# A change to a kernel

A Trainium2 kernel in raw Bass. Each change is traced through the code before it is run; then its result is given, and at the end why.

## The inputs

From the reference program:

~~~python
kernel_name = 'mk_adj_resnorm_d1_adj_r2_04b736'
_drawn_inputs = setup_inputs
def setup_inputs(seed: int=0):
    np.random.seed(seed)
    _w = jnp.asarray
    def _rec_inputs():
        import jax
        import jax.numpy as jnp
        _gk = jax.random.key(seed)
        x = 7.22e-05 + 1 * jax.random.normal(jax.random.fold_in(_gk, 1), (16, 512, 256), jnp.float32)
        _w = (1.0 + jnp.arange(512, dtype=jnp.float32)) ** (-0.5)
        _w = _w / _w.mean()
        _pij = jnp.clip(0.00390625 * _w[:, None] * _w[None, :], 0.0, 1.0)
        _a = jax.random.uniform(jax.random.fold_in(_gk, 2), (512, 512)) < _pij
        _a = jnp.logical_or(_a, jnp.swapaxes(_a, -1, -2))
        _a = jnp.logical_or(_a, jnp.eye(512, dtype=bool))
        _af = _a.astype(jnp.float32)
        _af = _af * jax.random.uniform(jax.random.fold_in(_gk, 3), (512, 512), jnp.float32, 0.05, 0.00390622)
        adj = _af
        return (x, adj)
    x, adj = _rec_inputs()
    def _L0_gnn_setup():
        import jax, jax.numpy as jnp
        import numpy as np
        B, N, D, T = (64, 128, 256, 3)
        def _lin(v, W, b):
            return jnp.einsum('...i,oi->...o', v, W) + b
        key = jax.random.key(seed)
        ks = jax.random.split(key, 12)
        s2 = 1.0 / np.sqrt(2 * D)
        s1 = 1.0 / np.sqrt(D)
        return {'x': jax.random.normal(ks[0], (B, N, D), jnp.float32), 'in_mat': jax.random.uniform(ks[1], (N, N), jnp.float32) / N, 'out_mat': jax.random.uniform(ks[2], (N, N), jnp.float32) / N, 'w3_w': jax.random.normal(ks[3], (D, 2 * D), jnp.float32) * s2, 'w3_b': jnp.zeros((D,), jnp.float32), 'u3_w': jax.random.normal(ks[4], (D, D), jnp.float32) * s1, 'u3_b': jnp.zeros((D,), jnp.float32), 'w4_w': jax.random.normal(ks[5], (D, 2 * D), jnp.float32) * s2, 'w4_b': jnp.zeros((D,), jnp.float32), 'w5_w': jax.random.normal(ks[6], (D, 2 * D), jnp.float32) * s2, 'w5_b': jnp.zeros((D,), jnp.float32), 'u5_w': jax.random.normal(ks[7], (D, D), jnp.float32) * s1, 'u5_b': jnp.zeros((D,), jnp.float32)}
    _L0_gnn_all = _L0_gnn_setup()
    _L0_gnn_in = {k: v for k, v in _L0_gnn_all.items() if k in ('w3_w', 'w3_b', 'u3_w', 'u3_b', 'w4_w', 'w4_b', 'w5_w', 'w5_b', 'u5_w', 'u5_b')}
    del _L0_gnn_all
    return {'x': x, 'adj': adj, 'L0_gnn_w3_w': _L0_gnn_in['w3_w'], 'L0_gnn_w3_b': _L0_gnn_in['w3_b'], 'L0_gnn_u3_w': _L0_gnn_in['u3_w'], 'L0_gnn_u3_b': _L0_gnn_in['u3_b'], 'L0_gnn_w4_w': _L0_gnn_in['w4_w'], 'L0_gnn_w4_b': _L0_gnn_in['w4_b'], 'L0_gnn_w5_w': _L0_gnn_in['w5_w'], 'L0_gnn_w5_b': _L0_gnn_in['w5_b'], 'L0_gnn_u5_w': _L0_gnn_in['u5_w'], 'L0_gnn_u5_b': _L0_gnn_in['u5_b']}
def setup_inputs(seed=0):
    import zlib
    import numpy as np
    out = dict(_drawn_inputs(seed))
    spreads = {'L0_gnn_w3_b': (0.0, 0.462),
     'L0_gnn_u3_b': (0.0, 0.409),
     'L0_gnn_w4_b': (0.0, 0.8),
     'L0_gnn_w5_b': (0.0, 0.1),
     'L0_gnn_u5_b': (0.0, 0.1)}
    factors = {'L0_gnn_w3_w': 3.969, 'L0_gnn_w4_w': 8.0}
    for name, (base, spread) in spreads.items():
        noise = np.random.default_rng([zlib.crc32(name.encode()), seed]).standard_normal(out[name].shape)
        drawn = base * np.exp(spread * noise) if base else spread * noise
        out[name] = jnp.asarray(drawn.astype(out[name].dtype))
    for name, factor in factors.items():
        out[name] = (out[name] * factor).astype(out[name].dtype)
    return out
~~~

## The kernel

This version passes the check below. Parts that the changes do not touch are left out, as marked.

~~~python
from contextlib import ExitStack
import concourse.bass as bass
from concourse import mybir
def gated_graph_steps_kernel(nc: bass.Bass, x, adj, w3_w, w3_b, u3_w, u3_b, w4_w, w4_b,
                             w5_w, w5_b, u5_w, u5_b, out):
    F32 = mybir.dt.float32
    F32R = mybir.dt.float32r
    ALU = mybir.AluOpType
    ACT = mybir.ActivationFunctionType
    P = 128
    B, N, D = x.shape
    STEPS = 3
    SLOTS = 2
    PAIRS = B // SLOTS
    UNITS = STEPS * SLOTS
    NT = N // P
    DT = D // P
    HALVES = 2
    EPS = 1e-5
    WARM_UPS = 9
    LAST_STEP = UNITS - SLOTS
    NORMALISED_IN = (1, 2)
    QUAD = 32
    QUADS = P // QUAD
    MOVES = QUADS
    assert NT == QUADS and DT == HALVES and N == 512 and PAIRS >= 3
    def half(p, k, j):
        return 2 * UNITS * p + (2 * k + j + 1)
    def part(p, s, j):
        return 2 * SLOTS * p + (2 * s + j + 1)
    def once(p, s):
        return SLOTS * p + (s + 1)
    def summed(p, s, t):
        return SLOTS * NT * p + (NT * s + t + 1)
    def stored(p):
        return 16 * (p + 1)
    def moved(p, k):
        return 16 * MOVES * STEPS * p + 16 * MOVES * (k // SLOTS + 1)
    def x_moved(p):
        return 16 * MOVES * (p + 1)
    ctx = ExitStack()
    with ctx:
        def sb(name, shape, dt=F32):
            return ctx.enter_context(nc.sbuf_tensor(name, shape, dt))
        def sem(name):
            return ctx.enter_context(nc.semaphore(name))
        WEIGHTS = ("u3", "w4", "w3", "w5", "u5")
        BIASES = ("w3", "w4", "w5", "u3", "u5")
        ROW = 2048
        RESERVED = 16512
        def pair_of(name, shape, dt):
            return [sb(f"{name}{s}", shape, dt) for s in range(SLOTS)]
        sb("to_row", [P, (-RESERVED % ROW) // 4])
        adjT_hi = sb("adjT_hi", [P, NT, N], F32R)
        adjT_lo = sb("adjT_lo", [P, NT, N], F32R)
        wT_hi = {w: sb(f"{w}T_hi", [P, DT, D], F32R) for w in WEIGHTS}
        wT_lo = {w: sb(f"{w}T_lo", [P, DT, D], F32R) for w in WEIGHTS}
        nat_hi = pair_of("nat_hi", [P, NT * D], F32R)
        nat_lo = pair_of("nat_lo", [P, NT * D], F32R)
        hT_hi = pair_of("hT_hi", [P, DT, N], F32R)
        hT_lo = pair_of("hT_lo", [P, DT, N], F32R)
# ... lines 62 to 65 left out
        ident = sb("ident", [P, P])
# ... lines 67 to 75 left out
        x_in = pair_of("x_in", [P, NT, D], F32)
# ... lines 77 to 81 left out
        hT = pair_of("hT", [P, DT, N], F32)
# ... lines 83 to 98 left out
        w_nat = {**w_sum, "u3": w_in["u3"], "u5": w_in["u5"]}
        banks = [ctx.enter_context(nc.psum_tensor(f"bank{i}", [P, N], F32)) for i in range(8)]
        row_bank, a_bank, gate_bank, v_bank = banks[0:2], banks[2:4], banks[4:6], banks[6:8]
        CHUNKS = 2
        WIDE = N // CHUNKS
        CHUNK_TILES = NT // CHUNKS
        chunk_bank = [v_bank, a_bank]
        tile_bank = row_bank + gate_bank
        PREP = [("adj", 0, 4), ("adj", 1, 5), ("adj", 2, 6), ("adj", 3, 7),
                ("u3", 0, 4), ("w4", 0, 5), ("u5", 0, 2), ("w3", 0, 6), ("w5", 0, 7)]
        SPLIT = {what: q + 1 for q, (what, i, bank) in enumerate(PREP)}
        x_loaded = [sem(f"x_loaded{s}") for s in range(SLOTS)]
        x_mixed_loaded = [sem(f"x_mixed_loaded{s}") for s in range(SLOTS)]
        x_kept = [sem(f"x_kept{s}") for s in range(SLOTS)]
        hT_moved = [sem(f"hT_moved{s}") for s in range(SLOTS)]
        nat_moved = [sem(f"nat_moved{s}") for s in range(SLOTS)]
        xT_moved = [sem(f"xT_moved{s}") for s in range(SLOTS)]
        y_stored = [sem(f"y_stored{s}") for s in range(SLOTS)]
        adj_loaded = [sem(f"adj_loaded{j}") for j in range(HALVES)]
        w_loaded = {w: sem(f"{w}_loaded") for w in WEIGHTS}
        bias_loaded = sem("bias_loaded")
        prep_done = sem("prep_done")
        x_transposed = sem("x_transposed")
        r_done = sem("r_done")
        z_done = sem("z_done")
        v_done = sem("v_done")
        last_v_done = sem("last_v_done")
        a_done = sem("a_done")
# ... lines 127 to 136 left out
        h_hi_ready = sem("h_hi_ready")
        nat_hi_ready = sem("nat_hi_ready")
# ... lines 139 to 141 left out
        first_hT_ready = sem("first_hT_ready")
# ... lines 143 to 151 left out
        h_lo_ready = sem("h_lo_ready")
        nat_lo_ready = sem("nat_lo_ready")
        a_lo_ready = sem("a_lo_ready")
# ... lines 155 to 168 left out
        scratch_ready = sem("scratch_ready")
# ... lines 170 to 174 left out
        x_rows = x.rearrange("b (t p) d -> b p t d", p=P)
        x_mixed_rows = x.rearrange("b (p t) d -> b p t d", p=P)
        out_rows = out.rearrange("b (t p) d -> b p t d", p=P)
        HALF = NT * D // HALVES
        def flat_half(t, j):
            return t[:, j * HALF:(j + 1) * HALF]
        def by_quads(t, j):
            return t[:, :].rearrange("p (c a i) -> p a c i", a=QUADS, i=QUAD)[:, 2 * j:2 * j + 2]
        def nat_half(t, j):
            return t[:, :].rearrange("p (a c i) -> p a c i", a=QUADS, i=QUAD)[:, 2 * j:2 * j + 2]
        def residual_rows(s, t):
            h_rows = nat[s][:, :].rearrange("p (a t d i) -> p t d a i", a=QUADS, t=NT, d=DT)
            x_row, y_row = (n[s][:, t, :].rearrange("p (d a i) -> p d a i", d=DT, a=QUADS)
                            for n in (x_res, y))
            return y_row, h_rows[:, t], x_row
        def last_row(s, t):
            h_row = nat[s][:, :].rearrange("p (a t x) -> p t a x", a=QUADS, t=NT)[:, t]
            parts = nat[s][:, :].rearrange("p (a t d i) -> p t d a i", a=QUADS, t=NT, d=DT)[:, t]
            return h_row, parts, y[s][:, t, :].rearrange("p (d a i) -> p d a i", d=DT, a=QUADS)
        def last_tile(t):
            return tile_bank[t][:, 0:D]
        def flat(t):
            return t[:, :, :].rearrange("p t d -> p (t d)")
        block = ctx.enter_context(nc.Block())
        @block.sync
        def _(sp):
            def move_h(p, k, quads=range(QUADS)):
                s = k % SLOTS
                sp.wait_ge(h_blocks_ready, half(p, k, 1))
                for a in quads:
                    sp.dma_start(nat[s][:, a * D:(a + 1) * D],
                                 h_blocks[s][a * QUAD:(a + 1) * QUAD, :].rearrange("j (b x) -> j b x", b=QUADS)
                                 ).then_inc(nat_moved[s], 16)
            def move_x(p, s):
                sp.wait_ge(x_blocks_ready, part(p, s, 1))
                for q in range(QUADS):
                    sp.dma_start(hT[s][:, :, q * P:(q + 1) * P],
                                 x_blocks[s][q * QUAD:(q + 1) * QUAD, :].rearrange("i (a d n) -> i a d n",
                                                                                  a=QUADS, d=DT)
                                 ).then_inc(hT_moved[s], 16)
            adj_rows = adj.rearrange("(t p) m -> p t m", p=P)
            columns = N // HALVES
            sp.dma_start(adj_in[:, :, 0:columns], adj_rows[:, :, 0:columns]).then_inc(adj_loaded[0], 16)
            sp.dma_start(x_in[0][:, :, :], x_rows[0]).then_inc(x_loaded[0], 16)
            sp.dma_start(adj_in[:, :, columns:N], adj_rows[:, :, columns:N]).then_inc(adj_loaded[1], 16)
            for w, src in (("u3", u3_w), ("w4", w4_w), ("w3", w3_w), ("w5", w5_w), ("u5", u5_w)):
                sp.dma_start(w_in[w][:, :, :], src.rearrange("(t p) i -> p t i", p=P)).then_inc(w_loaded[w], 16)
            sp.dma_start(x_in[1][:, :, :], x_rows[1]).then_inc(x_loaded[1], 16)
            sp.dma_start(x_mixed[1][:, :, :], x_mixed_rows[1]).then_inc(x_mixed_loaded[1], 16)
            move_x(0, 1)
            def move_last_x(p, s):
                sp.wait_ge(x_blocks_ready, part(p, 1, 1))
                for q in range(QUADS):
                    sp.dma_start(xT[s][:, :, q * P:(q + 1) * P],
                                 x_blocks[s][q * QUAD:(q + 1) * QUAD, :].rearrange("i (a d n) -> i a d n",
                                                                                  a=QUADS, d=DT)
                                 ).then_inc(xT_moved[s], 16)
            def store(p, s):
                sp.wait_ge(y_ready, once(p, s))
                sp.dma_start(out_rows[SLOTS * p + s], y[s][:, :, :]).then_inc(y_stored[s], 16)
            def pair(p, first, last):
                for k in range(UNITS - 1 if last else UNITS):
                    move_h(p, k, range(QUADS // 2) if last and k == LAST_STEP else range(QUADS))
                    if k < SLOTS and last:
                        move_last_x(p, k)
                    if k == 0 and not last:
                        if not first:
                            sp.wait_ge(y_summed, summed(p - 1, 1, NT - 1))
                        for s in range(SLOTS):
                            sp.wait_ge(x_loaded[s], 16 * p + 16)
                            sp.dma_start(x_res[s][:, :, :], x_in[s][:, :, :]).then_inc(x_kept[s], 16)
                    if k >= LAST_STEP and not last:
                        move_x(p + 1, k % SLOTS)
                    if k < LAST_STEP and not last:
                        if k == 0:
                            sp.wait_ge(nat_lo_ready, half(p, 1, 1))
                            sp.wait_ge(x_blocks_ready, part(p, 1, 1))
                            for s in range(SLOTS):
                                sp.wait_ge(x_kept[s], 16 * p + 16)
                        s = k % SLOTS
                        row = SLOTS * p + (SLOTS + s)
                        if k < SLOTS:
                            sp.dma_start(x_mixed[s][:, :, :], x_mixed_rows[row]).then_inc(x_mixed_loaded[s], 16)
                        else:
                            sp.dma_start(x_in[s][:, :, :], x_rows[row]).then_inc(x_loaded[s], 16)
                    if k in NORMALISED_IN and not first:
                        store(p - 1, NORMALISED_IN.index(k))
# ... lines 262 to 264 left out
            pair(PAIRS - 1, False, True)
            sp.wait_ge(last_y0_ready, NT)
            sp.dma_start(out_rows[B - 2], y[0][:, :, :]).then_inc(y_stored[0], 16)
            for c in range(CHUNKS):
                t = c * CHUNK_TILES
                sp.wait_ge(last_y_ready, c + 1)
                sp.dma_start(out_rows[B - 1][:, t, :], y[1][:, t, :]).then_inc(y_stored[1], 16)
            sp.wait_ge(y_stored[0], stored(PAIRS))
            sp.wait_ge(y_stored[1], stored(PAIRS) + 16 * (NT - 1))
        @block.gpsimd
        def _(pool):
            nc.gpsimd.memset(table_scratch[:, :], 0.0).then_inc(scratch_ready, 1)
            pool.sem_inc(x_mixed_loaded[0], 16)
            pool.sem_inc(x_blocks_ready, HALVES)
# ... lines 279 to 291 left out
            def inverse_deviation(p, s):
                pool.wait_ge(var_ready, once(p, s))
                nc.gpsimd.tensor_tensor(rstd[s][:, :], var_eps[s][:, :], minus_half[:, :],
                                        ALU.pow).then_inc(rstd_ready, 1)
# ... lines 296 to 305 left out
        def _(pe):
            def product(out, w_hi, w_lo, m_hi, m_lo, first, last, onto=False):
                nc.tensor.matmul(out, w_hi, m_hi, start=first, stop=False, skip_group_check=onto)
                nc.tensor.matmul(out, w_hi, m_lo, start=False, stop=False, skip_group_check=onto)
                return nc.tensor.matmul(out, w_lo, m_hi, start=False, stop=last, skip_group_check=onto)
            def weigh(bank, w, j, m_hi, m_lo, first=True, last=True, onto=False):
                for d in range(DT):
                    cols = slice(j * P, (j + 1) * P)
                    done = product(bank[:, :], wT_hi[w][:, d, cols], wT_lo[w][:, d, cols], m_hi[:, d, :], m_lo[:, d, :],
                                   first and d == 0, last and d == DT - 1, onto)
                return done
            def weigh_chunk(c, w, j, m_hi, m_lo, first, last):
                columns = slice(c * WIDE, (c + 1) * WIDE)
                out = chunk_bank[c][j][:, 0:WIDE]
                for d in range(DT):
                    cols = slice(j * P, (j + 1) * P)
                    done = product(out, wT_hi[w][:, d, cols], wT_lo[w][:, d, cols], m_hi[:, d, columns],
                                   m_lo[:, d, columns], first and d == 0, last and d == DT - 1)
                return done
            def last_candidate(p):
                k = UNITS - 1
                pe.wait_ge(v_ready, half(p, k - 1, 1))
                for c in range(CHUNKS):
                    for j in range(HALVES):
                        weigh_chunk(c, "w5", j, aT_hi, aT_lo, True, False)
                    if c == 0:
                        pe.wait_ge(rh_lo_ready, half(p, k, 1))
                    for j in range(HALVES):
                        weigh_chunk(c, "u5", j, rh_hi, rh_lo, False, True).then_inc(last_v_done, 1)
            def last_rows(p):
                pe.wait_ge(z_ready, half(p, UNITS - 1, 1))
                for c in range(CHUNKS):
                    for j in range(HALVES):
                        pe.wait_ge(last_h_ready, HALVES * c + j + 1)
                        for t in range(c * CHUNK_TILES, (c + 1) * CHUNK_TILES):
                            done = nc.tensor.transpose(last_tile(t)[:, j * P:(j + 1) * P],
                                                       hT[1][:, j, t * P:(t + 1) * P], ident[:, :])
                            if j == 1:
                                done.then_inc(last_transposed, 1)
            def first_rows(n, t, j):
                return n[0][:, t * D + j * P:t * D + (j + 1) * P]
            def first_high(t):
                pe.wait_ge(prep_hi, t + 1)
                pe.wait_ge(nat_hi_ready, half(0, 0, t // (NT // HALVES)))
                for j in range(HALVES):
                    nc.tensor.matmul(a_bank[j][:, :], first_rows(nat_hi, t, j), adjT_hi[:, t, :],
                                     start=t == 0, stop=False)
            def first_low(t, j):
                pe.wait_ge(prep_lo, t + 1)
                nc.tensor.matmul(a_bank[j][:, :], first_rows(nat_hi, t, j), adjT_lo[:, t, :],
                                 start=False, stop=False)
                pe.wait_ge(nat_lo_ready, half(0, 0, t // (NT // HALVES)))
                return nc.tensor.matmul(a_bank[j][:, :], first_rows(nat_lo, t, j), adjT_hi[:, t, :],
                                        start=False, stop=t == NT - 1)
            def adjacency(p, k, j):
                s = k % SLOTS
                for t in range(NT):
                    if j == 0 and t == 0:
                        pe.wait_ge(nat_lo_ready, half(p, k, 1))
                    hi, lo = (n[s][:, t * D + j * P:t * D + (j + 1) * P] for n in (nat_hi, nat_lo))
                    done = product(a_bank[j][:, :], hi, lo, adjT_hi[:, t, :], adjT_lo[:, t, :], t == 0, t == NT - 1)
                done.then_inc(a_done, 1)
            def prepare(q):
                what, i, bank = PREP[q]
                if what == "adj":
                    tiles = [adj_in[:, t, i * P:(i + 1) * P] for t in range(NT)]
                else:
                    tiles = [w_nat[what][:, t, d * P:(d + 1) * P] for d in range(DT) for t in range(DT)]
                for n, tile in enumerate(tiles):
                    done = nc.tensor.transpose(banks[bank][:, n * P:(n + 1) * P], tile, ident[:, :])
                done.then_inc(prep_done, 1)
            pe.wait_ge(warm_ready, 1)
            for _ in range(WARM_UPS):
                nc.tensor.matmul(v_bank[0][:, 0:P], warm[:, :], warm[:, :])
            pe.wait_ge(ident_ready, 1)
            pe.wait_ge(adj_loaded[0], 16)
            for q in range(NT // HALVES):
                prepare(q)
            pe.wait_ge(x_loaded[0], 16)
            for j in range(HALVES):
                for t in range(NT):
                    done = nc.tensor.transpose(row_bank[j][:, t * P:(t + 1) * P],
                                               x_in[0][:, t, j * P:(j + 1) * P], ident[:, :])
                done.then_inc(x_transposed, 1)
            for t in range(NT // HALVES):
                first_high(t)
            for j in range(HALVES):
                first_low(0, j)
            pe.wait_ge(adj_loaded[1], 16)
            for q in range(NT // HALVES, NT):
                prepare(q)
            for j in range(HALVES):
                first_low(1, j)
            for t in range(NT // HALVES, NT):
                first_high(t)
            for j in range(HALVES):
                for t in range(NT // HALVES, NT):
                    done = first_low(t, j)
                done.then_inc(a_done, 1)
            for q in range(NT, len(PREP)):
                w = PREP[q][0]
                if w in w_sum:
                    pe.wait_ge(w_added, 1 + list(w_sum).index(w))
                else:
                    pe.wait_ge(w_loaded[w], 16)
                if w == "u5":
                    pe.wait_ge(a_lo_ready, half(0, 0, 0))
                prepare(q)
            pe.wait_ge(prep_lo, SPLIT["u3"])
            def pair(p, last):
                for k in range(UNITS):
                    s = k % SLOTS
                    pe.wait_ge(h_lo_ready, half(p, k, 1))
                    if k > 0:
                        pe.wait_ge(z_ready, half(p, k - 1, 1))
                    for j in range(HALVES):
                        if k == 0 and j == 1:
                            pe.wait_ge(prep_lo, SPLIT["w4"])
                        weigh(gate_bank[j], "u3", j, hT_hi[s], hT_lo[s], last=False)
                    pe.wait_ge(a_lo_ready, half(p, k, 1))
                    for j in range(HALVES):
                        weigh(gate_bank[j], "w4", j, aT_hi, aT_lo, first=False).then_inc(r_done, 1)
                    if k == 0:
                        pe.wait_ge(prep_lo, len(PREP))
                    for j in range(HALVES):
                        pe.wait_ge(r_ready, half(p, k, j))
                        weigh(gate_bank[j], "w3", j, aT_hi, aT_lo, first=False, onto=True).then_inc(z_done, 1)
                    if last and k == UNITS - 1:
                        last_candidate(p)
                        continue
                    if k > 0:
                        pe.wait_ge(v_ready, half(p, k - 1, 1))
                    for j in range(HALVES):
                        weigh(v_bank[j], "w5", j, aT_hi, aT_lo, last=False)
                    pe.wait_ge(rh_lo_ready, half(p, k, 1))
                    for j in range(HALVES):
                        weigh(v_bank[j], "u5", j, rh_hi, rh_lo, first=False).then_inc(v_done, 1)
                    for j in range(HALVES):
                        adjacency(p, k + 1, j)
                if last:
                    last_rows(p)
                else:
                    pe.wait_ge(z_ready, half(p, UNITS - 1, 1))
                    pe.wait_ge(v_ready, half(p, UNITS - 1, 1))
            with pe.Fori(0, PAIRS - 1) as p:
                pair(p, False)
            pair(PAIRS - 1, True)
        @block.scalar
        def _(act):
            def state_hi(p, k, s, j):
                nc.scalar.copy(hT_hi[s][:, j, :], hT[s][:, j, :]).then_inc(h_hi_ready, 1)
            def x_state_hi(p, s):
                act.wait_ge(hT_moved[s], x_moved(p))
                for j in range(HALVES):
                    state_hi(p, s, s, j)
            def new_rows(p, s, halves=range(HALVES)):
                act.wait_ge(x_loaded[s], 16 * p + 16)
                for j in halves:
                    nc.scalar.copy(flat_half(nat_hi[s], j), flat_half(flat(x_in[s]), j)).then_inc(nat_hi_ready, 1)
            def a_high(p, k, j):
                act.wait_ge(a_done, half(p, k, j))
                nc.scalar.copy(aT_hi[:, j, :], a_bank[j][:, :]).then_inc(a_hi_ready, 1)
            def load_table():
                nc.scalar.activation(table_scratch[:, :], table_scratch[:, :], ACT.Sigmoid)
            act.wait_ge(scratch_ready, 1)
            load_table()
            for q, (what, i, bank) in enumerate(PREP):
                if q == 1:
                    new_rows(0, 0, [0])
                if q == NT // HALVES:
                    new_rows(0, 0, [1])
                    for j in range(HALVES):
                        act.wait_ge(x_transposed, j + 1)
                        nc.scalar.copy(hT_hi[0][:, j, :], row_bank[j][:, :]).then_inc(h_hi_ready, 1)
                if what == "u3":
                    for j in range(HALVES):
                        nc.scalar.copy(hT[0][:, j, :], row_bank[j][:, :]).then_inc(first_hT_ready, 1)
                    a_high(0, 0, 0)
                    a_high(0, 0, 1)
                act.wait_ge(prep_done, q + 1)
                dst = adjT_hi[:, i, :] if what == "adj" else flat(wT_hi[what])
                nc.scalar.copy(dst, banks[bank][:, :]).then_inc(prep_hi, 1)
            act.wait_ge(prep_lo, len(PREP))
            def pair(p, last):
                def candidate(k):
                    for j in range(HALVES):
                        act.wait_ge(v_done, half(p, k, j))
                        nc.scalar.activation(v_sb[:, j, :], v_bank[j][:, :], ACT.Tanh,
                                             bias=bias[:, 2, j:j + 1]).then_inc(v_ready, 1)
                def last_rows_move(p, a):
                    act.wait_ge(h_blocks_ready, half(p, LAST_STEP, 1))
                    act.dma_start(nat[0][:, a * D:(a + 1) * D],
                                  h_blocks[0][a * QUAD:(a + 1) * QUAD, :].rearrange("j (b x) -> j b x", b=QUADS)
                                  ).then_inc(nat_moved[0], 16)
                def first_slot_scaled(p, tiles):
                    for t in tiles:
                        _, parts, y_row = last_row(0, t)
                        nc.scalar.activation(y_row, parts, ACT.Identity, scale=rstd[0][:, t:t + 1],
                                             bias=shift[0][:, t:t + 1]).then_inc(last_y0_ready, 1)
                def last_candidate(p):
                    for c in range(CHUNKS):
                        columns = slice(c * WIDE, (c + 1) * WIDE)
                        if c == 1:
                            act.wait_ge(y_stored[0], stored(p))
                            act.wait_ge(nat_moved[0], moved(p, LAST_STEP))
                            act.wait_ge(shift_ready[0], 1)
                            first_slot_scaled(p, range(NT - 1))
                        for j in range(HALVES):
                            act.wait_ge(last_v_done, HALVES * c + j + 1)
                            nc.scalar.activation(v_sb[:, j, columns], chunk_bank[c][j][:, 0:WIDE], ACT.Tanh,
                                                 bias=bias[:, 2, j:j + 1]).then_inc(last_v_ready, 1)
                    first_slot_scaled(p, [NT - 1])
                for k in range(UNITS):
                    s = k % SLOTS
                    if 0 < k <= LAST_STEP:
                        for j in range(HALVES):
                            act.wait_ge(h_ready, half(p, k - 1, j))
                            state_hi(p, k + 1, 1 - s, j)
                    elif k == 0:
# ... lines 525 to 575 left out
        def _(dve):
            def new_rows_low(p, s, halves=range(HALVES)):
                for j in halves:
                    dve.wait_ge(nat_hi_ready, half(p, s, j))
                    nc.vector.tensor_tensor(flat_half(nat_lo[s], j), flat_half(flat(x_in[s]), j),
                                            flat_half(nat_hi[s], j), ALU.subtract).then_inc(nat_lo_ready, 1)
            def transpose_x(p, s):
                dve.wait_ge(x_mixed_loaded[s], 16 * p + 16)
                for d in range(DT):
                    nc.vector.transpose(
                        x_blocks[s][:, :].rearrange("p (a d r t) -> p d a t r", a=QUADS, d=DT, t=NT)[:, d],
                        x_mixed[s][:, :, :].rearrange("p t (d i a) -> p d a t i", d=DT, a=QUADS)[:, d],
                    ).then_inc(x_blocks_ready, 1)
            def state_low(p, k, s):
                for j in range(HALVES):
                    dve.wait_ge(h_hi_ready, half(p, k, j))
                    nc.vector.tensor_tensor(hT_lo[s][:, j, :], hT[s][:, j, :], hT_hi[s][:, j, :],
                                            ALU.subtract).then_inc(h_lo_ready, 1)
            def a_low(p, k, j):
                dve.wait_ge(a_hi_ready, half(p, k, j))
                nc.vector.tensor_tensor(aT_lo[:, j, :], a_bank[j][:, :], aT_hi[:, j, :],
                                        ALU.subtract).then_inc(a_lo_ready, 1)
            def prepare_low(q):
                what, i, bank = PREP[q]
                hi, lo = (adjT_hi[:, i, :], adjT_lo[:, i, :]) if what == "adj" else \
                    (flat(wT_hi[what]), flat(wT_lo[what]))
                dve.wait_ge(prep_hi, q + 1)
                nc.vector.tensor_tensor(lo, banks[bank][:, :], hi, ALU.subtract).then_inc(prep_lo, 1)
            def add_difference():
                dve.wait_ge(w_loaded["w3"], 16)
                dve.wait_ge(w_added, 1)
                nc.vector.tensor_tensor(w_sum["w3"], w_in["w3"][:, :, 0:D], w_sum["w4"],
                                        ALU.subtract).then_inc(w3_part_ready, 1)
                dve.wait_ge(w3_part_ready, 1)
                nc.vector.tensor_tensor(w_sum["w3"], w_sum["w3"], w_in["w3"][:, :, D:2 * D],
                                        ALU.add).then_inc(w_added, 1)
            def add_weight_halves(w):
                dve.wait_ge(w_loaded[w], 16)
                nc.vector.tensor_tensor(w_sum[w], w_in[w][:, :, 0:D], w_in[w][:, :, D:2 * D],
                                        ALU.add).then_inc(w_added, 1)
            nc.vector.memset(warm[:, :], 0.0).then_inc(warm_ready, 1)
            for q in range(NT):
                if q in (1, 2):
                    new_rows_low(0, 0, [q - 1])
                if q == NT - 1:
                    add_weight_halves("w4")
                prepare_low(q)
            for j in range(HALVES):
                dve.wait_ge(h_hi_ready, half(0, 0, j))
                dve.wait_ge(first_hT_ready, j + 1)
                nc.vector.tensor_tensor(hT_lo[0][:, j, :], hT[0][:, j, :], hT_hi[0][:, j, :],
                                        ALU.subtract).then_inc(h_lo_ready, 1)
            add_difference()
            a_low(0, 0, 0)
            add_weight_halves("w5")
            prepare_low(NT)
            a_low(0, 0, 1)
            for q in range(NT + 1, len(PREP)):
                prepare_low(q)
            dve.wait_ge(bias_loaded, 16 * len(BIASES))
            for i, (a, b) in enumerate((("w3", "u3"), ("w4", "u3"), ("w5", "u5"))):
                nc.vector.tensor_tensor(bias[:, i, :], bias_in[:, BIASES.index(a), :],
                                        bias_in[:, BIASES.index(b), :], ALU.add).then_inc(bias_ready, 1)
            transpose_x(0, 1)
            dve.wait_ge(first_hT_ready, HALVES)
            def pair(p, first, last):
                def update(k, between=None, after=None):
                    s = k % SLOTS
                    def diff(j):
                        dve.wait_ge(v_ready, half(p, k, j))
                        nc.vector.tensor_tensor(change[:, j, :], v_sb[:, j, :], hT[s][:, j, :],
                                                ALU.subtract).then_inc(diff_ready, 1)
                    def gate(j):
                        dve.wait_ge(diff_ready, half(p, k, j))
                        dve.wait_ge(z_ready, half(p, k, j))
                        nc.vector.tensor_tensor(change[:, j, :], z_sb[:, j, :], change[:, j, :],
                                                ALU.mult).then_inc(change_ready, 1)
                    def add(j):
                        dve.wait_ge(change_ready, half(p, k, j))
                        old = hT[s]
                        if last and k == LAST_STEP:
                            dve.wait_ge(xh_ready[s], j + 1)
                            old = xT[s]
                        nc.vector.tensor_tensor(hT[s][:, j, :], old[:, j, :], change[:, j, :],
                                                ALU.add).then_inc(h_ready, 1)
                    def blocks(j):
                        dve.wait_ge(h_ready, half(p, k, j))
                        nc.vector.transpose(
                            h_blocks[s][:, :].rearrange("p (b t d i) -> p d b t i", b=QUADS, t=NT, d=DT)[:, j],
                            hT[s][:, j, :].rearrange("p (t j b) -> p b t j", t=NT, b=QUADS),
                        ).then_inc(h_blocks_ready, 1)
# ... lines 667 to 686 left out
                def residual(p, s):
                    dve.wait_ge(y_stored[s], stored(p))
                    dve.wait_ge(x_kept[s], 16 * p + 16)
                    dve.wait_ge(nat_moved[s], moved(p, LAST_STEP + s))
                    for t in range(NT):
                        nc.vector.tensor_tensor(*residual_rows(s, t), ALU.add).then_inc(y_summed, 1)
                def add_x(s):
                    dve.wait_ge(xT_moved[s], 16 * QUADS)
                    dve.wait_ge(h_ready, half(p, LAST_STEP - SLOTS + s, 1))
                    for j in range(HALVES):
                        nc.vector.tensor_tensor(xT[s][:, j, :], hT[s][:, j, :], xT[s][:, j, :],
                                                ALU.add).then_inc(xh_ready[s], 1)
                def shift_by_mean(s, tiles):
                    nc.vector.scalar_tensor_tensor(shift[s][:, tiles], moments[s][:, tiles, 0], -1.0,
                                                   rstd[s][:, tiles], ALU.mult, ALU.mult
                                                   ).then_inc(shift_ready[s], 1)
                def row_statistics(tiles):
                    dve.wait_ge(nat_moved[0], moved(p, LAST_STEP))
                    for t in tiles:
                        nc.vector.bn_stats(stats[0][:, t, :], last_row(0, t)[0])
                def last_unit():
                    k, s = UNITS - 1, 1
                    def share(j):
                        dve.wait_ge(z_ready, half(p, k, j))
                        nc.vector.tensor_tensor(rh[:, j, WIDE:N], z_sb[:, j, WIDE:N], hT[s][:, j, WIDE:N],
                                                ALU.mult).then_inc(last_share_ready, 1)
                    def keep(j):
                        dve.wait_ge(xh_ready[s], j + 1)
                        dve.wait_ge(last_share_ready, j + 1)
                        nc.vector.tensor_tensor(xT[s][:, j, WIDE:N], xT[s][:, j, WIDE:N], rh[:, j, WIDE:N],
                                                ALU.subtract).then_inc(last_kept, 1)
                    def diff(j):
                        dve.wait_ge(last_v_ready, j + 1)
                        nc.vector.tensor_tensor(change[:, j, 0:WIDE], v_sb[:, j, 0:WIDE],
                                                hT[s][:, j, 0:WIDE], ALU.subtract).then_inc(last_diff_ready, 1)
                    def gate(j):
                        dve.wait_ge(z_ready, half(p, k, j))
                        dve.wait_ge(last_diff_ready, j + 1)
                        nc.vector.tensor_tensor(change[:, j, 0:WIDE], z_sb[:, j, 0:WIDE],
                                                change[:, j, 0:WIDE], ALU.mult).then_inc(last_gated, 1)
                    def add(j):
                        dve.wait_ge(xh_ready[s], j + 1)
                        dve.wait_ge(last_gated, j + 1)
                        nc.vector.tensor_tensor(hT[s][:, j, 0:WIDE], xT[s][:, j, 0:WIDE], change[:, j, 0:WIDE],
                                                ALU.add).then_inc(last_h_ready, 1)
                    def gate_candidate(j):
                        dve.wait_ge(last_v_ready, HALVES + j + 1)
                        nc.vector.tensor_tensor(change[:, j, WIDE:N], z_sb[:, j, WIDE:N], v_sb[:, j, WIDE:N],
                                                ALU.mult).then_inc(last_gated, 1)
                    def add_candidate(j):
                        dve.wait_ge(last_kept, j + 1)
                        dve.wait_ge(last_gated, HALVES + j + 1)
                        nc.vector.tensor_tensor(hT[s][:, j, WIDE:N], xT[s][:, j, WIDE:N], change[:, j, WIDE:N],
                                                ALU.add).then_inc(last_h_ready, 1)
# ... lines 741 to 753 left out
                    def scale(c):
                        t = c * CHUNK_TILES
                        dve.wait_ge(last_rstd_ready, c + 1)
                        shift_by_mean(s, slice(t + 1, t + 2))
                        nc.vector.tensor_scalar(y[s][:, t, :], last_tile(t), moments[s][:, t, 0:1],
                                                rstd[s][:, t:t + 1], ALU.subtract, ALU.mult
                                                ).then_inc(last_y_ready, 1)
# ... lines 761 to 781 left out
                def variance(p, s):
                    dve.wait_ge(moments_ready, once(p, s))
                    nc.vector.tensor_scalar(var_eps[s][:, :], moments[s][:, :, 1], EPS, None,
                                            ALU.add).then_inc(var_ready, 1)
                def statistics(p, s):
                    for t in range(NT):
                        dve.wait_ge(y_summed, summed(p, s, t))
                        nc.vector.bn_stats(stats[s][:, t, :], y[s][:, t, :])
                    aggregate(p, s)
                def aggregate(p, s):
                    dve.drain()
                    for t in range(NT):
                        done = nc.vector.bn_aggr(moments[s][:, t, :], stats[s][:, t, :])
                    done.then_inc(moments_ready, 1)
                    variance(p, s)
                def normalise(p, s):
                    dve.wait_ge(rstd_ready, once(p, s))
                    for t in range(NT):
                        done = nc.vector.tensor_scalar(y[s][:, t, :], y[s][:, t, :], moments[s][:, t, 0:1],
                                                       rstd[s][:, t:t + 1], ALU.subtract, ALU.mult)
                    done.then_inc(y_ready, 1)
# ... lines 803 to 847 left out
_INS = ['x', 'adj', 'L0_gnn_w3_w', 'L0_gnn_w3_b', 'L0_gnn_u3_w', 'L0_gnn_u3_b', 'L0_gnn_w4_w', 'L0_gnn_w4_b',
        'L0_gnn_w5_w', 'L0_gnn_w5_b', 'L0_gnn_u5_w', 'L0_gnn_u5_b']
_OUTS = [((16, 512, 256), 'float32')]
def kernel(**inputs):
# ... lines 852 to 857 left out
    for name in _INS:
        a = _np.ascontiguousarray(inputs[name])
        arrays[f"in_{name}_dram"] = a
        args.append(nc.dram_tensor(f"in_{name}_dram", a.shape, _mybir.dt.from_np(a.dtype), kind="ExternalInput").ap())
    for i, (shape, dtype) in enumerate(_OUTS):
        dt = _mybir.dt.from_np(_np.dtype(dtype))
        args.append(nc.dram_tensor(f"out_{i}_dram", shape, dt, kind="ExternalOutput").ap())
# ... lines 865 to 868 left out
~~~

## The check

Each version is built for the chip and then run in the instruction-level simulator with its race detector on. The run must end, and the outputs must be finite and agree with the reference within bounds. A version can fail by a data race, a semaphore race, a deadlock, NaN or inf, wrong values, a read of memory that it has not written, or a refusal by the build. The simulator fills memory that was never written with NaN and refuses most reads of bytes that still belong to an earlier tile.

## Change 1, to the kernel above

~~~diff
--- before.py
+++ after.py
@@ -105,7 +105,7 @@
         chunk_bank = [v_bank, a_bank]
         tile_bank = row_bank + gate_bank
         PREP = [("adj", 0, 4), ("adj", 1, 5), ("adj", 2, 6), ("adj", 3, 7),
-                ("u3", 0, 4), ("w4", 0, 5), ("u5", 0, 2), ("w3", 0, 6), ("w5", 0, 7)]
+                ("u3", 0, 4), ("w4", 0, 5), ("w3", 0, 6), ("w5", 0, 7), ("u5", 0, 0)]
         SPLIT = {what: q + 1 for q, (what, i, bank) in enumerate(PREP)}
         x_loaded = [sem(f"x_loaded{s}") for s in range(SLOTS)]
         x_mixed_loaded = [sem(f"x_mixed_loaded{s}") for s in range(SLOTS)]
@@ -114,6 +114,7 @@
         nat_moved = [sem(f"nat_moved{s}") for s in range(SLOTS)]
         xT_moved = [sem(f"xT_moved{s}") for s in range(SLOTS)]
         y_stored = [sem(f"y_stored{s}") for s in range(SLOTS)]
+        first_rows_loaded = sem("first_rows_loaded")
         adj_loaded = [sem(f"adj_loaded{j}") for j in range(HALVES)]
         w_loaded = {w: sem(f"{w}_loaded") for w in WEIGHTS}
         bias_loaded = sem("bias_loaded")
@@ -215,7 +216,8 @@
             adj_rows = adj.rearrange("(t p) m -> p t m", p=P)
             columns = N // HALVES
             sp.dma_start(adj_in[:, :, 0:columns], adj_rows[:, :, 0:columns]).then_inc(adj_loaded[0], 16)
-            sp.dma_start(x_in[0][:, :, :], x_rows[0]).then_inc(x_loaded[0], 16)
+            for tiles, loaded in ((slice(0, NT // HALVES), first_rows_loaded), (slice(NT // HALVES, NT), x_loaded[0])):
+                sp.dma_start(x_in[0][:, tiles, :], x_rows[0][:, tiles, :]).then_inc(loaded, 16)
             sp.dma_start(adj_in[:, :, columns:N], adj_rows[:, :, columns:N]).then_inc(adj_loaded[1], 16)
             for w, src in (("u3", u3_w), ("w4", w4_w), ("w3", w3_w), ("w5", w5_w), ("u5", u5_w)):
                 sp.dma_start(w_in[w][:, :, :], src.rearrange("(t p) i -> p t i", p=P)).then_inc(w_loaded[w], 16)
@@ -240,6 +242,8 @@
                     if k == 0 and not last:
                         if not first:
                             sp.wait_ge(y_summed, summed(p - 1, 1, NT - 1))
+                        if first:
+                            sp.wait_ge(first_rows_loaded, 16)
                         for s in range(SLOTS):
                             sp.wait_ge(x_loaded[s], 16 * p + 16)
                             sp.dma_start(x_res[s][:, :, :], x_in[s][:, :, :]).then_inc(x_kept[s], 16)
@@ -350,13 +354,25 @@
                 for j in range(HALVES):
                     nc.tensor.matmul(a_bank[j][:, :], first_rows(nat_hi, t, j), adjT_hi[:, t, :],
                                      start=t == 0, stop=False)
-            def first_low(t, j):
+            def first_rows_low(t):
+                pe.wait_ge(nat_lo_ready, half(0, 0, t // (NT // HALVES)))
+                for j in range(HALVES):
+                    nc.tensor.matmul(a_bank[j][:, :], first_rows(nat_lo, t, j), adjT_hi[:, t, :],
+                                     start=False, stop=False)
+            def first_adj_low(t):
                 pe.wait_ge(prep_lo, t + 1)
-                nc.tensor.matmul(a_bank[j][:, :], first_rows(nat_hi, t, j), adjT_lo[:, t, :],
-                                 start=False, stop=False)
-                pe.wait_ge(nat_lo_ready, half(0, 0, t // (NT // HALVES)))
-                return nc.tensor.matmul(a_bank[j][:, :], first_rows(nat_lo, t, j), adjT_hi[:, t, :],
-                                        start=False, stop=t == NT - 1)
+                for j in range(HALVES):
+                    done = nc.tensor.matmul(a_bank[j][:, :], first_rows(nat_hi, t, j), adjT_lo[:, t, :],
+                                            start=False, stop=t == NT - 1)
+                    if t == NT - 1:
+                        done.then_inc(a_done, 1)
+            def first_transposed(tiles):
+                for j in range(HALVES):
+                    for t in tiles:
+                        done = nc.tensor.transpose(row_bank[j][:, t * P:(t + 1) * P],
+                                                   x_in[0][:, t, j * P:(j + 1) * P], ident[:, :])
+                    if tiles[-1] == NT - 1:
+                        done.then_inc(x_transposed, 1)
             def adjacency(p, k, j):
                 s = k % SLOTS
                 for t in range(NT):
@@ -378,39 +394,38 @@
             for _ in range(WARM_UPS):
                 nc.tensor.matmul(v_bank[0][:, 0:P], warm[:, :], warm[:, :])
             pe.wait_ge(ident_ready, 1)
-            pe.wait_ge(adj_loaded[0], 16)
-            for q in range(NT // HALVES):
-                prepare(q)
-            pe.wait_ge(x_loaded[0], 16)
-            for j in range(HALVES):
-                for t in range(NT):
-                    done = nc.tensor.transpose(row_bank[j][:, t * P:(t + 1) * P],
-                                               x_in[0][:, t, j * P:(j + 1) * P], ident[:, :])
-                done.then_inc(x_transposed, 1)
-            for t in range(NT // HALVES):
-                first_high(t)
-            for j in range(HALVES):
-                first_low(0, j)
-            pe.wait_ge(adj_loaded[1], 16)
-            for q in range(NT // HALVES, NT):
-                prepare(q)
-            for j in range(HALVES):
-                first_low(1, j)
-            for t in range(NT // HALVES, NT):
-                first_high(t)
-            for j in range(HALVES):
-                for t in range(NT // HALVES, NT):
-                    done = first_low(t, j)
-                done.then_inc(a_done, 1)
-            for q in range(NT, len(PREP)):
-                w = PREP[q][0]
+            def prepare_weight(w):
                 if w in w_sum:
                     pe.wait_ge(w_added, 1 + list(w_sum).index(w))
                 else:
                     pe.wait_ge(w_loaded[w], 16)
-                if w == "u5":
-                    pe.wait_ge(a_lo_ready, half(0, 0, 0))
-                prepare(q)
+                prepare(SPLIT[w] - 1)
+            pe.wait_ge(adj_loaded[0], 16)
+            prepare(0)
+            prepare(1)
+            pe.wait_ge(first_rows_loaded, 16)
+            first_transposed(range(NT // HALVES))
+            first_high(0)
+            first_adj_low(0)
+            first_rows_low(0)
+            first_high(1)
+            pe.wait_ge(x_loaded[0], 16)
+            first_transposed(range(NT // HALVES, NT))
+            first_adj_low(1)
+            first_rows_low(1)
+            pe.wait_ge(adj_loaded[1], 16)
+            prepare(2)
+            prepare(3)
+            prepare_weight("u3")
+            for t in range(NT // HALVES, NT):
+                first_high(t)
+                first_rows_low(t)
+            for t in range(NT // HALVES, NT):
+                first_adj_low(t)
+            for w in ("w4", "w3", "w5"):
+                prepare_weight(w)
+            pe.wait_ge(first_hT_ready, 1)
+            prepare_weight("u5")
             pe.wait_ge(prep_lo, SPLIT["u3"])
             def pair(p, last):
                 for k in range(UNITS):
@@ -467,24 +482,34 @@
                 nc.scalar.copy(aT_hi[:, j, :], a_bank[j][:, :]).then_inc(a_hi_ready, 1)
             def load_table():
                 nc.scalar.activation(table_scratch[:, :], table_scratch[:, :], ACT.Sigmoid)
-            act.wait_ge(scratch_ready, 1)
-            load_table()
-            for q, (what, i, bank) in enumerate(PREP):
-                if q == 1:
-                    new_rows(0, 0, [0])
-                if q == NT // HALVES:
-                    new_rows(0, 0, [1])
-                    for j in range(HALVES):
-                        act.wait_ge(x_transposed, j + 1)
-                        nc.scalar.copy(hT_hi[0][:, j, :], row_bank[j][:, :]).then_inc(h_hi_ready, 1)
-                if what == "u3":
-                    for j in range(HALVES):
-                        nc.scalar.copy(hT[0][:, j, :], row_bank[j][:, :]).then_inc(first_hT_ready, 1)
-                    a_high(0, 0, 0)
-                    a_high(0, 0, 1)
+            def prepare_high(q):
+                what, i, bank = PREP[q]
                 act.wait_ge(prep_done, q + 1)
                 dst = adjT_hi[:, i, :] if what == "adj" else flat(wT_hi[what])
                 nc.scalar.copy(dst, banks[bank][:, :]).then_inc(prep_hi, 1)
+            def first_rows_high(j, loaded):
+                act.wait_ge(loaded, 16)
+                nc.scalar.copy(flat_half(nat_hi[0], j), flat_half(flat(x_in[0]), j)).then_inc(nat_hi_ready, 1)
+            act.wait_ge(scratch_ready, 1)
+            load_table()
+            prepare_high(0)
+            first_rows_high(0, first_rows_loaded)
+            prepare_high(1)
+            first_rows_high(1, x_loaded[0])
+            for j in range(HALVES):
+                act.wait_ge(x_transposed, j + 1)
+                nc.scalar.copy(hT_hi[0][:, j, :], row_bank[j][:, :]).then_inc(h_hi_ready, 1)
+            prepare_high(2)
+            prepare_high(3)
+            prepare_high(SPLIT["u3"] - 1)
+            for j in range(HALVES):
+                act.wait_ge(h_lo_ready, j + 1)
+                nc.scalar.copy(hT[0][:, j, :], row_bank[j][:, :]).then_inc(first_hT_ready, 1)
+            a_high(0, 0, 0)
+            prepare_high(SPLIT["w4"] - 1)
+            a_high(0, 0, 1)
+            for q in range(SPLIT["w4"], len(PREP)):
+                prepare_high(q)
             act.wait_ge(prep_lo, len(PREP))
             def pair(p, last):
                 def candidate(k):
@@ -614,23 +639,23 @@
                 nc.vector.tensor_tensor(w_sum[w], w_in[w][:, :, 0:D], w_in[w][:, :, D:2 * D],
                                         ALU.add).then_inc(w_added, 1)
             nc.vector.memset(warm[:, :], 0.0).then_inc(warm_ready, 1)
-            for q in range(NT):
-                if q in (1, 2):
-                    new_rows_low(0, 0, [q - 1])
-                if q == NT - 1:
-                    add_weight_halves("w4")
-                prepare_low(q)
+            for t in range(NT // HALVES):
+                prepare_low(t)
+                new_rows_low(0, 0, [t])
             for j in range(HALVES):
                 dve.wait_ge(h_hi_ready, half(0, 0, j))
-                dve.wait_ge(first_hT_ready, j + 1)
-                nc.vector.tensor_tensor(hT_lo[0][:, j, :], hT[0][:, j, :], hT_hi[0][:, j, :],
+                nc.vector.tensor_tensor(hT_lo[0][:, j, :], row_bank[j][:, :], hT_hi[0][:, j, :],
                                         ALU.subtract).then_inc(h_lo_ready, 1)
+            for t in range(NT // HALVES, NT):
+                prepare_low(t)
+            prepare_low(SPLIT["u3"] - 1)
+            add_weight_halves("w4")
             add_difference()
+            add_weight_halves("w5")
             a_low(0, 0, 0)
-            add_weight_halves("w5")
-            prepare_low(NT)
+            prepare_low(SPLIT["w4"] - 1)
             a_low(0, 0, 1)
-            for q in range(NT + 1, len(PREP)):
+            for q in range(SPLIT["w4"], len(PREP)):
                 prepare_low(q)
             dve.wait_ge(bias_loaded, 16 * len(BIASES))
             for i, (a, b) in enumerate((("w3", "u3"), ("w4", "u3"), ("w5", "u5"))):
~~~

### Trace

1. The hunks, in order.
 - PREP: `u5` moves from index 6, bank 2, to index 8, bank 0; `w3` and `w5` become 6 and 7, still banks 6 and 7.
 - Semaphores: `first_rows_loaded` is new.
 - SP start: the load of `x_in[0]` splits into tiles 0-1 (`first_rows_loaded`) and tiles 2-3 (`x_loaded[0]`).
 - SP pair: a wait on `first_rows_loaded` is added when `first`.
 - PE helpers: `first_low` becomes `first_rows_low` and `first_adj_low`; `first_transposed` is added. Banks 0-3, `a_done`, `x_transposed`.
 - PE prologue is reordered; the wait on `a_lo_ready` before `u5` gives way to `first_hT_ready >= 1`.
 - ACT prologue is unrolled; copies into `hT[0]` wait on `h_lo_ready`.
 - DVE prologue: `hT_lo[0]` comes from `row_bank`; the weight sums move.

2. Does every reader of `x_in[0]` wait for its part? Each DMA adds 16 to its own semaphore. PE waits `first_rows_loaded, 16` before transposing tiles 0-1 and `x_loaded[0], 16` before tiles 2-3. ACT's half 0 is flat columns 0-511, that is tiles 0-1, and waits `first_rows_loaded`; half 1 waits `x_loaded[0]`. DVE's `new_rows_low` waits `nat_hi_ready` 1 and 2, which follow those ACT copies. SP copies to `x_res` after both semaphores. The Trainium skill, on DMA, says that only the full 16 means the data landed and that two DMAs on one queue are unordered; with one semaphore per DMA no count mixes.

3. Do later values of `x_loaded[0]` still fit? The first load adds 16, so `16 * p + 16` is met at p = 0, and each following load adds 16 again. The reload at k = 2 of pair 0 overwrites tiles 0-1 as well; SP itself waited on `first_rows_loaded` and `x_kept` before issuing it, so writer and writer are ordered. The call with `first` is in a left-out line; `first` is already used there as a Python flag.

4. PE accumulation into banks 2 and 3. Order per bank: high 0 (start), adj_low 0, rows_low 0, high 1, adj_low 1, rows_low 1, high 2, rows_low 2, high 3, rows_low 3, adj_low 2, adj_low 3 (stop). That is 12 products, the full set of three for four tiles. Only high 0 clears bits, and the transposes between go to banks 0, 1, 4, 6, 7. The Trainium skill's page on PSUM confines `first_mm` clearing to the written bank, so the open groups keep their sums. `a_done` becomes 1 after bank 2's last product and 2 after bank 3's; `half(0,0,j)` asks for exactly 1 and 2.

5. Operands of those products. high t waits `prep_hi >= t+1` and `nat_hi_ready` 1 for t = 0, 1 and 2 for t = 2, 3. rows_low t waits `nat_lo_ready` 1 or 2 and uses `adjT_hi` t, already waited for by high t. adj_low t waits `prep_lo >= t+1`. Each read has its writer ahead of it.

6. `x_transposed`: the first call, range(0, 2), ends at 1 and increments nothing. The second ends at 3: j = 0 gives 1 when bank 0 holds all four tiles, j = 1 gives 2 for bank 1. Could ACT read bank 0 while PE writes there? PE is then on bank 1 only, and matmuls complete in program order. No overlap.

7. Row banks between ACT and DVE. ACT copies bank j to `hT_hi` and raises `h_hi_ready` to j+1. DVE waits for that and reads bank j. ACT reads bank j again for `hT[0]` only after `h_lo_ready >= j+1`. While DVE is on bank 0, ACT may be on bank 1 for `hT_hi`; DVE moves to bank 1 only on `h_hi_ready >= 2`. The subtract has a single PSUM input and an SBUF output, legal for VectorE.

8. `u5` into bank 0. PE waits `first_hT_ready >= 1`. That follows ACT's second read of bank 0, which follows `h_lo_ready >= 1` (DVE's read), which follows `h_hi_ready >= 1` (ACT's first read). ACT may still be copying bank 1 at that moment, a different bank. All three readers of bank 0 are finished.

9. Reuse of banks 4 to 7. `u3` in bank 4 needs the readers of adj 0 gone: adj_low 0 waited `prep_lo >= 1`, and DVE's subtract follows ACT's copy. `w4` in bank 5: adj_low 1 waited 2. `w3` in bank 6: adj_low 2 waited 3. `w5` in bank 7: adj_low 3 waited 4. The warm-ups in bank 6 precede adj 2 on the same engine. Then gate bank 4 waits `prep_lo >= SPLIT["u3"]` = 5, bank 5 waits 6, and the v banks come after `prep_lo >= 9`.

10. Can the three engines block each other? ACT: high 0, rows 0, high 1, rows 1, `hT_hi` twice, high 2, 3, 4, `hT[0]` twice, a_high 0, high 5, a_high 1, high 6-8. DVE: low 0, rows 0, low 1, rows 1, `hT_lo` twice, low 2, 3, 4, three sums, a_low 0, low 5, a_low 1, low 6-8.
 - PE's first_high(0) needs prep_hi 1 and nat_hi 1, available after prepare(0) and the load. first_high(1) needs prep_hi 2, which follows prepare(1).
 - DVE's second row half needs nat_hi 2, requiring only `x_loaded[0]`; PE's adj_low(1) needs low 1, which DVE does before it.
 - ACT's high 2 waits until PE passes adj_low(1) and rows_low(1); these need prep_lo 2 and nat_lo 1 only.
 - ACT's high 4 needs prepare `u3`, placed before first_high(2). ACT's h_lo wait is met before DVE's low 2.
 - a_done needs prep_lo 4, available without a_high. DVE's low 4 needs ACT's high 4; the sums follow and need no PE event.
 - PE's `w4` needs w_added 1, raised before a_low 0. ACT's high 5 follows it. `u5` needs first_hT 1, already issued before a_high 0.
 No cycle results.

11. Counts of `w_added`: the sums still run w4, w3, w5, and `add_difference` still waits for 1. PE uses `1 + list(w_sum).index(w)`; the dictionary's order is left out but unchanged, and the sum order DVE produces is unchanged too.

12. Could moving the w5 sum ahead of `a_low(0, 0, 0)` matter if `w_sum` shares storage with another buffer? `w_sum` is defined in left-out lines. By then DVE has passed `prep_hi >= 5`, so the PE transposes of `adj_in` and `x_in[0]` are complete, and the sum is later than DVE's writes to `hT_lo[0]`. What is no longer finished are the first products, which read `nat_*[0]` and `adjT_*`, live operands unsuited to sharing. The printed lines give no fault here.

13. The earlier write of `hT_lo[0]` precedes low 2, while PE may still read `adj_in`. `hT_lo` is allocated by its own `pair_of`, with 4 KiB per slot, so nothing printed overlaps. Its PE reader waits `h_lo_ready >= 2`. DVE's later use of `hT[0]` keeps `dve.wait_ge(first_hT_ready, HALVES)`.

14. Removed waits. The one on `a_lo_ready` before `u5` protected bank 2, which `u5` no longer uses. adjacency(0, 1) rewrites banks 2 and 3 after `a_lo_ready >= 2` in the pair. `first_hT_ready` before the subtract protected a read of `hT[0]`, now a read of `row_bank`. One more semaphore and no SBUF growth.

15. Weighing: no certain fault stands, and the only residue is unseen storage sharing. The riskiest new access is the write of `u5` into bank 0, closed by `pe.wait_ge(first_hT_ready, 1)` together with `act.wait_ge(h_lo_ready, j + 1)`. The forecast is that the version passes.

Verdict before the run: it passes the check (chance of passing: 92 in 100).

### Result

The version passed the check. It also gave the right result on a Trainium2 chip.

## Why change 1 passed

A near version failed with a data race:

~~~text
PsumBankConflict: PSUM bank conflict (core 0): Activation READ(bank0) and the earlier DVE READ(bank0) both use PSUM bank 0, partitions 0-31, and nothing orders them: the earlier instruction is DVE instruction #6 and engine Activation is only synchronized with DVE instructions through #4.
Prior Instruction I-2049 : DVE TensorTensor wait:S[h_hi_ready]>=1 out=[dt.float32r@hT_lo0_set:[[1024, 128], [1, 512]]] in=[dt.float32@bank0_set:[[512, 128], [1, 512]], dt.float32r@hT_hi0_set:[[1024, 128], [1, 512]]] op=AluOpType.subtract  update:S[h_lo_ready]++1
[cut]
~~~

From that version to this one:

~~~diff
--- before.py
+++ after.py
@@ -426,5 +426,4 @@
                 prepare_weight(w)
             pe.wait_ge(first_hT_ready, 1)
-            pe.wait_ge(h_lo_ready, 1)
             prepare_weight("u5")
             pe.wait_ge(prep_lo, SPLIT["u3"])
@@ -505,4 +504,5 @@
             prepare_high(SPLIT["u3"] - 1)
             for j in range(HALVES):
+                act.wait_ge(h_lo_ready, j + 1)
                 nc.scalar.copy(hT[0][:, j, :], row_bank[j][:, :]).then_inc(first_hT_ready, 1)
             a_high(0, 0, 0)
~~~

The easiest place to break is bank 0. `hT_lo[0]` is now computed from `row_bank[j]`, while ACT reads the same bank again for `hT[0]`. The PSUM page of the Trainium skill says that two engines on one bank and quadrant collide, reads against reads included, so both reads must be ordered. The added `act.wait_ge(h_lo_ready, j + 1)` does this: ACT's second read of bank j follows DVE's subtract of bank j. ACT's first read precedes it through `dve.wait_ge(h_hi_ready, half(0, 0, j))`.

The near version had no such wait on ACT. Its message names the DVE subtract that reads bank 0 and updates `h_lo_ready`, DVE instruction #6 (memset, low 0, rows 0, low 1, rows 1, subtract), with ACT synchronized only through #4. The ACT instruction is cut off; it is likely the copy of `row_bank[0]` into `hT[0]`.

The near version kept `pe.wait_ge(h_lo_ready, 1)`, but that ordered only PE's later `u5` transposes. Its removal is safe here: `first_hT_ready >= 1` now comes from a copy that itself waited for `h_lo_ready >= 1`. The `u5` write to bank 0 therefore follows all three reads.

The trace in hindsight. The forecast was right. Step 7 decided it by ordering ACT's second read after DVE's; step 8 carried that order to the `u5` write. One false claim, in step 10: "DVE's second row half needs nat_hi 2, requiring only `x_loaded[0]`". ACT runs `prepare_high(1)` first, which waits `prep_done >= 2`, and before that waits for `first_rows_loaded` and `prep_done >= 1`. PE issues `prepare(0)` and `prepare(1)` before any wait on DVE's lows, so there is still no cycle. Steps 3, 11 and 12 leaned on left-out lines (the call of `pair`, `w_sum` and its storage); the pass shows no fault there.

To carry over. When an operand moves from an SBUF copy to the PSUM bank itself, order every other engine's read of that bank against the new read, and then check that a later bank reuse follows all of those reads.
